# A change to a kernel

A Trainium2 kernel in raw Bass. Each change is traced through the code before it is run; then its result is given, and at the end why.

## The inputs

From the reference program:

~~~python
kernel_name = 'mk_recurrent_d2_jaxref_r8_5f2796'
~~~

The reference program's inputs, by name, type and shape:

~~~text
L0_attn_x: float32 [8, 512, 128]
L0_attn_down_w: float32 [128, 64]
L0_attn_down_b: float32 [64]
L0_attn_up_w: float32 [64, 128]
L0_attn_up_b: float32 [128]
L0_attn_norm1_w: float32 [64]
L0_attn_norm2_w: float32 [128]
L0_attn_qkv1_w: float32 [32, 96]
L0_attn_qkv1_b: float32 [96]
L0_attn_proj1_w: float32 [32, 32]
L0_attn_proj1_b: float32 [32]
L0_attn_rpb1: float32 [19, 8]
L0_attn_qkv2_w: float32 [32, 96]
L0_attn_qkv2_b: float32 [96]
L0_attn_proj2_w: float32 [32, 32]
L0_attn_proj2_b: float32 [32]
L0_attn_rpb2: float32 [39, 8]
L0_attn_ffn_w1: float32 [128, 256]
L0_attn_ffn_b1: float32 [256]
L0_attn_ffn_w2: float32 [256, 128]
L0_attn_ffn_b2: float32 [128]
L0_ffn_gate_w: float32 [8, 128]
L0_ffn_gate_b: float32 [8]
L0_ffn_w1: float32 [8, 256, 128]
L0_ffn_b1: float32 [8, 256]
L0_ffn_w3: float32 [8, 256, 128]
L0_ffn_b3: float32 [8, 256]
L0_ffn_w2: float32 [8, 128, 128]
L0_ffn_b2: float32 [8, 128]
L0_ffn_sw1: float32 [256, 128]
L0_ffn_sb1: float32 [256]
L0_ffn_sw3: float32 [256, 128]
L0_ffn_sb3: float32 [256]
L0_ffn_sw2: float32 [128, 128]
L0_ffn_sb2: float32 [128]
L1_attn_wq: float32 [128, 128]
L1_attn_wk: float32 [128, 128]
L1_attn_wv: float32 [128, 128]
L1_attn_wo: float32 [128, 128]
L1_attn_pope_bias: float32 [16, 8]
L1_ffn_ln_weight: float32 [128]
L1_ffn_router_w: float32 [128, 8]
L1_ffn_w1: float32 [8, 128, 352]
L1_ffn_w3: float32 [8, 128, 352]
L1_ffn_w2: float32 [8, 352, 128]
~~~

## The kernel

This version passes the check below. Parts that the changes do not touch are left out, as marked.

~~~python
from contextlib import ExitStack
import numpy as np
import concourse.bass as bass
from concourse import mybir
F32 = mybir.dt.float32
F32R = mybir.dt.float32r
ALU = mybir.AluOpType
ACT = mybir.ActivationFunctionType
AX = mybir.AxisListType
B, T, D = 8, 512, 128
FIRST = -1
NT = T // 128
E = 8
WIN = (10, 20)
SHIFT = (5, 10)
NWIN = (13, 7)
GRP = (WIN[0] * NWIN[0], WIN[1] * NWIN[1])
PADT = 520
XIT_W = SHIFT[1] + 4 * GRP[1]
CHUNKS = [(1, w, 1) for w in range(NWIN[1])] + [(0, 0, 5), (0, 5, 5), (0, 10, 3)]
CHUNK_AT = {5: (0, 2), 6: (2, 4), 7: (4, 6), 8: (6, 8), 9: (8, 10)}
WEXP_AT = (12, 13)
FRONT = 19
AHEAD = 2
OUT_AT = {4: 0, 8: 1, 12: 2, 16: 3}
TURN_AT = {6: 0, 10: 1, 14: 2, 17: 3}
S_AT = (0, NWIN[0] * WIN[0] ** 2)
S_W = S_AT[1] + NWIN[1] * WIN[1] ** 2
H1, HD1 = 16, 8
FF = 352
FCH = [(0, 128), (128, 128), (256, 96)]
NCH = len(FCH)
V_W = H1 * (HD1 + 1) + 32 - (HD1 + 1)
SMALL = 51
SETUP_H, SETUP_V, SETUP_P, SETUP_A = 4, 13, 41, 2
SETUP_W = SETUP_V + 2
CHUNKS_BY = 28
LEAD = 10
SROWS = 48
LIMIT, ALPHA = 7.0, 1.702
COUNTED = {
    "TensorE":
        "tp tp0 logits gpair lpair y cwt proj up ffn1 ffn2 qk v fh1 fh3 mpair y1 oq mt st pv wo "
        "f_tp down f_logits qkv S",
    "ScalarE":
        "evac evac0 lexp h3g h3l th ys ys1 cwT ppT sqs sqs0 gelu qabs qexp qln v_sb fth ex silu silu0 "
        "f_evac f_lexp qkv_sb wexp0 wexp1",
    "GpSimd":
        "rstd rstd0 lc xb emb_sin acc acc1 pstep f_rstd f_xb wsub1 wpv1",
    "VectorE":
        "stats xn lsub cw cw0 gused lused gg a x1 h h0 layer0 xrh mag "
        "emb_cos hi lo mx m2 fused oe ot out step "
        "f_stats f_xn f_lsub xi_sq xi prod S_sb wmax0 wmax1 wsub0 wsum0 wsum1 wpv0 wout0 wout1",
    "DMA":
        "stacked max_stacked",
    "all":
        "arrived",
}
def plan1():
    pairs, out, c = 2 * H1, [], 0
    for n in range(pairs + 1):
        upto = min(E * NCH, LEAD + (E * NCH - LEAD) * n // CHUNKS_BY)
        while c < upto:
            out.append(("chunk", c))
            if c % NCH == 1 and c > NCH:
                out.append(("down", c // NCH - 1))
            c += 1
            if c == E * NCH:
                out.append(("down", E - 1))
        if n < pairs:
            out.append(("max", n))
    return out
def ff_bank(c, s):
    return (4, 5, 7)[(2 * c + s) % 3]
def build(nc, A):
    ctx = ExitStack()
    with ctx:
        def sb(name, shape, dt=F32):
            return ctx.enter_context(nc.sbuf_tensor(name, shape, dt))
        sem = {n: ctx.enter_context(nc.semaphore(n)) for n in " ".join(COUNTED.values()).split()}
        numbers = sorted(s.num for s in sem.values())
        counted = range(numbers[0], numbers[-1] + 1)
        assert len(counted) == len(numbers)
        released = ctx.enter_context(nc.semaphore("released"))
        seen = ctx.enter_context(nc.semaphore("seen"))
        x_loaded = ctx.enter_context(nc.semaphore("x_loaded"))
        small_loaded = ctx.enter_context(nc.semaphore("small_loaded"))
        w0_loaded = ctx.enter_context(nc.semaphore("w0_loaded"))
        moe_loaded = ctx.enter_context(nc.semaphore("moe_loaded"))
        stage_loaded = ctx.enter_context(nc.semaphore("stage_loaded"))
        zeroed = ctx.enter_context(nc.semaphore("zeroed"))
        setup = ctx.enter_context(nc.semaphore("setup"))
        setup_pool = ctx.enter_context(nc.semaphore("setup_pool"))
        setup_act = ctx.enter_context(nc.semaphore("setup_act"))
        stacked, max_stacked, arrived = sem["stacked"], sem["max_stacked"], sem["arrived"]
        stored = ctx.enter_context(nc.semaphore("stored"))
        IDENT = sb("IDENT", [128, 128])
        HEADSUM = sb("HEADSUM", [128, 128])
        REV = sb("REV", [128, E])
        NHALF = sb("NHALF", [128, NT])
        DOWN = sb("DOWN", [128, 64])
        DOWNB = sb("DOWNB", [128, 64])
        N1W = sb("N1W", [64, 1])
        N2W = sb("N2W", [128, 1])
        WQKV = sb("WQKV", [64, 2, 96])
        QKVB = sb("QKVB", [128, 2, 3])
        PROJ = sb("PROJ", [128, 2, 4, 32])
        PROJB = sb("PROJB", [64, 1])
        UPW = sb("UPW", [64, 128])
        UPB = sb("UPB", [128, 128])
        RPB = [sb(f"RPB{r}", [128, 2 * WIN[r] - 1]) for r in range(2)]
        BIAS = [sb(f"BIAS{r}", [128, WIN[r], WIN[r]]) for r in range(2)]
        MASK = [sb(f"MASK{r}", [128, WIN[r], WIN[r]]) for r in range(2)]
# ... lines 114 to 117 left out
        GATEW = sb("GATEW", [128, E])
        GATEB = sb("GATEB", [128, E])
# ... lines 120 to 124 left out
        WATT = sb("WATT", [128, 4, 128])
        POPEB = sb("POPEB", [128, 1])
        TRIG = sb("TRIG", [128, 4, T])
        PB = sb("PB", [128, 6])
        LNW = sb("LNW", [128, 1])
        ROUTW = sb("ROUTW", [128, E])
        W1H = sb("W1H", [128, E, 2, FF], F32R)
        W1L = sb("W1L", [128, E, 2, FF], F32R)
        W1D = sb("W1D", [128, E, NCH, 128])
        XIN = sb("XIN", [128, NT, 128])
        STAT = sb("STAT", [128, NT, 6])
        MV = sb("MV", [128, NT, 2])
        VAR = sb("VAR", [128, NT])
        RSTD = sb("RSTD", [128, NT])
        SQ = sb("SQ", [128, NT])
        XA = sb("XA", [128, NT, 128])
        XNT = sb("XNT", [128, T])
        XI = sb("XI", [128, NT, 64])
        XIT = sb("XIT", [64, XIT_W])
        QKV = [sb(f"QKV{r}", [128, 3, GRP[r]]) for r in range(2)]
        SC = sb("SC", [128, 4096])
        WM = [sb(f"WM{r}", [128, GRP[r]]) for r in range(2)]
        WO = [sb(f"WO{r}", [128, GRP[r]]) for r in range(2)]
        X1 = sb("X1", [128, NT, 128])
        H = sb("H", [128, NT, 128])
        HT = sb("HT", [128, T])
        G = sb("G", [128, 2, 512])
        S0 = sb("S0", [128, NT, 128])
        RT = sb("RT", [128, 8, NT, E])
        RS = sb("RS", [128, 6, NT])
        CW = sb("CW", [128, NT, E])
        WORK = sb("WORK", [128, 1024 + S_W])
        ACC = sb("ACC", [128, NT, 128])
        XRH = sb("XRH", [128, T], F32R)
        XRL = sb("XRL", [128, T], F32R)
        QS = sb("QS", [128, 8, T], F32R)
        KS = sb("KS", [128, 8, T], F32R)
        V = sb("V", [128, NT, V_W])
        MX = sb("MX", [128, NT, H1])
        DEN = sb("DEN", [128, 4, 16])
        PS = ctx.enter_context(nc.psum_tensor("PS", [128, 8, 512], F32))
        A4 = WORK[:, 0:2048].rearrange("p (c n) -> p c n", c=4)
        A8 = WORK[:, 0:4096].rearrange("p (c n) -> p c n", c=8)
        AA, H3 = A4[:, 0:2, :], A4[:, 2:4, :]
        UL = WORK[:, 2048:4096].rearrange("p (c b n) -> p c b n", c=2, b=2)
        TH = WORK[:, 4096:5120].rearrange("p (c n) -> p c n", c=2)
        WS = WORK[:, 1024:1024 + S_W]
        PPT = HT[0:64, :]
        CWT = XA[0:E].rearrange("p t f -> p (t f)")
        XN = X1
        YS = S0
        EH = SC[:, 0:4 * T].rearrange("p (c n) -> p c n", c=4)
        M2 = G[0:H1]
        EF = UL.rearrange("p a b n -> p (a b) n")
        P = SC[:, 0:4096].rearrange("p (s a n) -> p s a n", s=2, a=4)
        STAGE = SC[:, 0:4 * 2 * FF].rearrange("p (e b f) -> p e b f", e=4, b=2)
        ntok = lambda ap: ap.rearrange("p (t f) -> p t f", t=NT)
        def bc(ap, shape, axis):
            return ap.unsqueeze(axis).to_broadcast(shape)
        def end_pass(eng, i, last=False):
            all_done(eng, i, last)
            eng.sem_inc(arrived, 1)
            eng.wait_ge(released, i + 2)
        def all_done(eng, i, last):
            if i is not FIRST:
                eng.wait_ge(sem["out"], 1)
            if not last:
                eng.wait_ge(sem["layer0"], 1)
        block = ctx.enter_context(nc.Block())
        @block.sync
        def _(sp):
# ... lines 196 to 200 left out
            def small(dst, src):
                sp.dma_start(dst, src).then_inc(small_loaded, 16)
                n[0] += 1
# ... lines 204 to 238 left out
            for c, (f, m) in enumerate(FCH):
                sp.dma_start(W1D[0:m, :, c, :], A["w2"][:, f:f + m, :].rearrange("e f d -> f e d")).then_inc(moe_loaded, 16)
            for half in range(2):
                if half:
# ... lines 243 to 245 left out
                sp.dma_start(STAGE[:, :, 1, :], A["w3"][es].rearrange("e d f -> d e f")).then_inc(stage_loaded, 16)
            def one_pass(i, last):
                if not last:
                    sp.dma_start(XIN[:], x_t[i + 1]).then_inc(x_loaded, 16)
                for part, src in (("hi", EH), ("lo", EF)):
                    sp.wait_ge(sem[part], 1)
                    for dst, first, blocks in ((QS, 0, (0, 0, 1)), (KS, 2, (0, 1, 0))):
                        for r, low in enumerate(blocks):
# ... lines 254 to 260 left out
                for par in range(2):
                    for part in range(2):
                        row = 64 * par + SROWS + part
                        sp.dma_start(QS[row:row + 1, :, :].bitcast(F32),
                                     M2[8 * par:8 * par + 8, part, :]).then_inc(max_stacked, 16)
                sp.wait_ge(sem["out"], 1)
                sp.dma_start(y_t[i], S0[:]).then_inc(stored, 16)
# ... lines 268 to 276 left out
        def _(pe):
            def signal(ins, name):
                ins.then_inc(sem[name], 1)
            def transposes(i, src, rows, bank, name="tp"):
                for t in range(NT):
                    ins = pe.transpose(PS[0:rows, bank, 128 * t:128 * t + 128], src[:, t, :], IDENT[:])
                signal(ins, name)
            def tok_matmul(bank, width, lhs, rhs, name):
                out = PS[:, bank, 0:NT * width].rearrange("p (t f) -> p t f", t=NT)
                for t in range(NT):
                    ins = pe.matmul(out[:, t, :], lhs[:, 128 * t:128 * t + 128], rhs, start=True, stop=True)
                signal(ins, name)
            def expert_pairs(k):
                for pair, ready, used in ((0, "gpair", "gused"), (1, "lpair", "lused")):
                    if k:
                        pe.wait_ge(sem[used], k)
                    for m in range(2):
                        ins = pe.matmul(PS[:, 2 * pair + m, :], W0[:, k, 2 * pair + m, :], XNT[:],
                                        start=True, stop=True)
                    signal(ins, ready)
            def layer0(i):
                for k in range(E + 3):
                    if k <= E and (k or i is FIRST):
                        expert_pairs(k)
                    if k >= 2:
# ... lines 302 to 308 left out
                        for t in range(NT):
                            out = PS[:, 6 + e % 2, 128 * t:128 * t + 128]
                            if shared:
                                pe.matmul(out, CWT[:, 128 * t:128 * t + 128], B0D[:], start=True, stop=False)
                            ins = pe.matmul(out, AA[:, e % 2, 128 * t:128 * t + 128], W0D[:, e, :],
                                            start=not shared, stop=True)
                        signal(ins, "y")
                    tail0(i, k)
# ... lines 317 to 322 left out
            def front(i, n):
                if n == 0:
                    pe.wait_ge(sem["f_xn"], 1)
                    transposes(i, XN, 128, 4, "f_tp")
                if n == 1:
                    pe.wait_ge(sem["f_evac"], 1)
                    for t in range(NT):
                        ins = pe.matmul(PS[:, 5, 256 + E * t:256 + E * t + E], XNT[:, 128 * t:128 * t + 128], GATEW[:],
                                        start=True, stop=True)
                    signal(ins, "f_logits")
                    tok_matmul(5, 64, XNT, DOWN[:], "down")
                if n == 3:
                    pe.wait_ge(sem["xi"], 1)
                    transposes(i, XI, 64, 4, "f_tp")
                if n == 4:
                    pe.wait_ge(sem["f_evac"], 2)
                    pe.wait_ge(sem["f_lsub"], 1)
                    for r in range(2):
                        for g in range(4):
                            for c in range(3):
                                a = SHIFT[r] + g * GRP[r]
                                ins = pe.matmul(PS[32 * g:32 * g + 32, 5 - r, c * GRP[r]:(c + 1) * GRP[r]],
                                                WQKV[:, r, 32 * c:32 * c + 32], XIT[:, a:a + GRP[r]],
                                                start=True, stop=True)
                        signal(ins, "qkv")
                if n - 1 in CHUNK_AT:
                    for c in range(*CHUNK_AT[n - 1]):
                        r, w, m = CHUNKS[c]
                        width = m * WIN[r] ** 2
                        pe.wait_ge(sem["prod"], c + 1)
                        if c >= 2:
                            pe.wait_ge(sem["S_sb"], c - 1)
                        else:
                            pe.wait_ge(sem["qkv_sb"], 2)
                        signal(pe.matmul(PS[:, 4 + c % 2, 0:width], HEADSUM[:], G[:, c % 2, 0:width],
                                         start=True, stop=True), "S")
            def tail0(i, k):
                if k == 1:
                    pe.wait_ge(sem["wout0"], 1)
                    pe.wait_ge(sem["wout1"], 1)
                    for r in range(2):
                        for g in range(4):
                            a = SHIFT[r] + g * GRP[r]
                            n = min(GRP[r], T - a)
                            out = PS[32 * r:32 * r + 32, 4, :]
                            ins = pe.matmul(out[:, a:a + n], PROJ[:, r, g, :], WO[r][:, 0:n], start=True, stop=True)
                        ins = pe.matmul(out[:, 0:SHIFT[r]], PROJ[:, r, 3, :],
                                        WO[r][:, PADT - a:PADT - a + SHIFT[r]], start=True, stop=True)
                    signal(ins, "proj")
                if k == 2:
                    pe.wait_ge(sem["ppT"], 1)
                    if i is not FIRST:
                        pe.wait_ge(sem["out"], 1)
                    tok_matmul(5, 128, PPT, UPW[:], "up")
                    pe.wait_ge(sem["cw0"], 1)
                    for t in range(NT):
                        ins = pe.transpose(PS[0:E, 7, 128 * t:128 * t + 128], CW[:, t, :], IDENT[:])
                    signal(ins, "cwt")
                if k == 5:
                    pe.wait_ge(sem["h0"], 1)
                    transposes(i, H, 128, 4, "tp0")
                if k == 6:
                    pe.wait_ge(sem["evac0"], 1)
                    for c in range(2):
                        signal(pe.matmul(PS[:, 5 - c, :], FW1[:, 128 * c:128 * c + 128], HT[:],
                                         start=True, stop=True), "ffn1")
            def scores_for_max(i, h, half):
                n = 2 * h + half
                if n >= 2:
                    pe.wait_ge(sem["mx"], n - 1)
                rows = slice(64 * (h % 2), 64 * (h % 2) + SROWS)
                for s in range(2):
                    t = 2 * half + s
                    ins = pe.matmul(PS[:, 2 * half + s, :], QS[rows, h // 2, 128 * t:128 * t + 128],
                                    KS[rows, h // 2, :], start=True, stop=True)
                signal(ins, "mpair")
            def ff_pair(i, c):
                e, (f, m) = c // NCH, FCH[c % NCH]
                for s in range(2):
                    if s == 0 and c >= 2:
                        pe.wait_ge(sem["fused"], c - 1)
                    if s == 1 and c:
                        pe.wait_ge(sem["fth"], c)
                    for n, (w, x) in enumerate(((W1H, XRH), (W1H, XRL), (W1L, XRH))):
                        ins = pe.matmul(PS[0:m, ff_bank(c, s), :], w[:, e, s, f:f + m], x[:], start=n == 0, stop=n == 2)
                    signal(ins, ("fh1", "fh3")[s])
            def ff_down(i, e):
                pe.wait_ge(sem["fused"], NCH * (e + 1))
                if e:
                    pe.wait_ge(sem["ys1"], e)
                for c, (f, m) in enumerate(FCH):
                    for t in range(NT):
                        ins = pe.matmul(PS[:, 6, 128 * t:128 * t + 128],
                                        A8[0:m, (NCH * e + c) % 8, 128 * t:128 * t + 128], W1D[0:m, e, c, :],
                                        start=c == 0 and t == 0, stop=c == NCH - 1 and t == NT - 1,
                                        skip_group_check=True)
                signal(ins, "y1")
            def layer1(i, last):
                pe.wait_ge(sem["xn"], 1)
                transposes(i, X1, 128, 0)
                pe.wait_ge(sem["evac"], 1)
                for n in range(2):
                    signal(pe.matmul(PS[:, 2 + n, :], WATT[:, n, :], XNT[:], start=True, stop=True), "qk")
                tok_matmul(0, 128, XNT, WATT[:, 2, :], "v")
                pe.wait_ge(sem["h"], 1)
                transposes(i, H, 128, 1)
                pe.wait_ge(sem["evac"], 2)
                tok_matmul(6, E, HT, ROUTW[:], "logits")
                pe.wait_ge(sem["xrh"], 2)
                for what, n in plan1():
                    if what == "chunk":
                        ff_pair(i, n)
                    elif what == "down":
                        if n == 0:
                            pe.wait_ge(sem["lsub"], 1)
                        ff_down(i, n)
                    else:
                        if n == 0:
# ... lines 441 to 443 left out
                pe.wait_ge(sem["mx"], 32)
                pe.wait_ge(sem["fused"], E * NCH)
                for t in range(NT):
                    ins = pe.transpose(PS[0:H1, 7, 128 * t:128 * t + 128], MX[:, t, :], IDENT[:])
                signal(ins, "mt")
                if not last:
                    for n in range(AHEAD):
                        front(i, n)
                pe.wait_ge(max_stacked, 16 * 4)
                for n in range(4 * NT + 2):
                    if n < 4 * NT:
                        k = n % NT
                        for half in range(2):
                            if n:
                                pe.wait_ge(sem["ex"], 2 * n - 1 + half)
                            for a in range(2 * half, 2 * half + 2):
                                h = n // NT * 4 + a
                                rows = slice(64 * (h % 2), 64 * (h % 2) + SROWS + 2)
                                ins = pe.matmul(PS[:, a, :], KS[rows, h // 2, 128 * k:128 * k + 128],
                                                QS[rows, h // 2, :], start=True, stop=True)
                            signal(ins, "st")
                    if 1 <= n <= 4 * NT:
# ... lines 466 to 469 left out
                        if n == 5:
                            pe.wait_ge(sem["ys1"], E)
                        if g >= 2 and k == 0:
                            pe.wait_ge(sem["ot"], g - 1)
                        for a in range(4):
# ... lines 475 to 478 left out
                    if n in TURN_AT:
# ... lines 480 to 484 left out
                        signal(ins, "oq")
                    if not last:
                        front(i, n + AHEAD)
                if not last:
                    expert_pairs(0)
                pe.wait_ge(sem["ot"], 4)
# ... lines 491 to 500 left out
            end_pass(pe, FIRST)
            pe.wait_ge(moe_loaded, 16 * NCH)
            pe.wait_ge(setup, SETUP_W)
            with pe.Fori(0, B - 1) as i:
                layer1(i, False)
                layer0(i)
                end_pass(pe, i)
            layer1(B - 1, True)
            end_pass(pe, B - 1, True)
        @block.scalar
        def _(act):
            def go(name, *a, **k):
                act.activation(*a, **k).then_inc(sem[name], 1)
# ... lines 514 to 518 left out
            def layer0(i):
                act.wait_ge(sem["wout0"], 1)
                act.wait_ge(sem["wout1"], 1)
                for k in range(E + 3):
                    if k <= E:
                        for s, (ready, used, done) in enumerate((("gpair", "gused", "h3g"), ("lpair", "lused", "h3l"))):
                            act.wait_ge(sem[ready], k + 1)
                            if k:
                                act.wait_ge(sem[used], k)
                            go(done, H3[:, s, :], PS[:, 2 * s + 1, :], ACT.Identity, bias=B0[:, k, 2 * s + 1:2 * s + 2])
                        act.wait_ge(sem["gg"], k + 1)
                        if k >= 2:
                            act.wait_ge(sem["a"], k - 1)
                        go("th", TH[:, k % 2, :], UL[:, k % 2, 0, :], ACT.Silu, scale=ALPHA)
                    if k >= 2:
# ... lines 534 to 537 left out
                        if e:
                            act.wait_ge(sem["acc"], e)
                        weighted(6 + e % 2, "ys", CW[:, :, e:e + 1] if e < E else None)
                    tail0(i, k)
                act.wait_ge(sem["acc"], E + 1)
                go("silu0", TH[:, 0, :], ACC[:].rearrange("p t f -> p (t f)"), ACT.Tanh, scale=0.5)
            def weighted(bank, name, gate):
                for t in range(NT):
                    ins = act.activation(YS[:, t, :], PS[:, bank, 128 * t:128 * t + 128], ACT.Copy,
                                         scale=1.0 / ALPHA if gate is None else gate[:, t, :])
                ins.then_inc(sem[name], 1)
            def front(i, n):
                if n == 0:
                    act.wait_ge(sem["f_tp"], 1)
                    go("f_evac", XNT[:], PS[:, 4, :], ACT.Copy)
                if n == 2:
                    act.wait_ge(sem["f_lsub"], 1)
                    go("f_lexp", RT[:, 1], RT[:, 0], ACT.Exp)
                if n == 3:
                    act.wait_ge(sem["f_tp"], 2)
                    act.activation(XIT[:, 0:T], PS[0:64, 4, :], ACT.Copy, scale=N1W[:, 0:1])
                    go("f_evac", XIT[:, PADT:PADT + SHIFT[1]], PS[0:64, 4, 0:SHIFT[1]], ACT.Copy, scale=N1W[:, 0:1])
                if n == 4:
                    for r in range(2):
                        act.wait_ge(sem["qkv"], r + 1)
                        for c in range(3):
                            ins = act.activation(QKV[r][:, c, :], PS[:, 5 - r, c * GRP[r]:(c + 1) * GRP[r]],
                                                 ACT.Identity, bias=QKVB[:, r, c:c + 1], scale=0.5 if c == 0 else 1.0)
                        ins.then_inc(sem["qkv_sb"], 1)
                if n in WEXP_AT:
                    r = WEXP_AT.index(n)
                    act.wait_ge(sem[f"wsub{r}"], 1)
                    s = WS[:, S_AT[r]:S_AT[r] + GRP[r] * WIN[r]]
                    go(f"wexp{r}", s, s, ACT.Exp)
            def tail0(i, k):
                if k == 1:
                    act.wait_ge(sem["proj"], 1)
                    if i is not FIRST:
                        act.wait_ge(sem["wo"], 1)
                    go("ppT", PPT, PS[0:64, 4, :], ACT.Identity, bias=PROJB[:, 0:1])
                if k == 2:
                    act.wait_ge(sem["cwt"], 1)
                    if i is not FIRST:
                        act.wait_ge(sem["out"], 1)
                    go("cwT", CWT, PS[0:E, 7, :], ACT.Copy, scale=ALPHA ** 2)
# ... lines 583 to 592 left out
            def square_sums(name):
                for t in range(NT):
                    ins = act.activation(H[:, t, :], X1[:, t, :], ACT.Square, accum_out=SQ[:, t:t + 1])
                ins.then_inc(sem[name], 1)
            def layer1(i, last):
                act.wait_ge(sem["xn"], 1)
                square_sums("sqs")
                act.wait_ge(sem["tp"], 1)
                go("evac", XNT[:], PS[:, 0, :], ACT.Copy)
                for n in range(2):
                    act.wait_ge(sem["qk"], n + 1)
                    go("qabs", AA[:, n, :], PS[:, 2 + n, :], ACT.Abs)
                act.wait_ge(sem["tp"], 2)
                go("evac", HT[:], PS[:, 1, :], ACT.Copy, scale=LNW[:, 0:1])
                for n in range(2):
                    act.wait_ge(sem["qabs"], n + 1)
                    go("qexp", AA[:, n, :], AA[:, n, :], ACT.Exp, scale=-1.0)
                act.wait_ge(sem["lsub"], 1)
                go("lexp", RT[:, 1], RT[:, 0], ACT.Exp)
                for n in range(2):
                    act.wait_ge(sem["qexp"], n + 1)
                    go("qln", AA[:, n, :], AA[:, n, :], ACT.Ln, bias=1.0)
                act.wait_ge(sem["v"], 1)
                heads = V[:, :, 0:H1 * (HD1 + 1)].rearrange("p t (h d) -> p t h d", h=H1)
                go("v_sb", heads[:, :, :, 0:HD1], PS[:, 0, :].rearrange("p (t h d) -> p t h d", t=NT, h=H1), ACT.Copy)
                for what, n in plan1():
                    if what == "chunk":
                        m = FCH[n % NCH][1]
                        act.wait_ge(sem["fh1"], n + 1)
                        if n >= 2:
                            act.wait_ge(sem["fused"], n - 1)
                        go("fth", TH[0:m, n % 2, :], PS[0:m, ff_bank(n, 0), :], ACT.Silu)
                    elif what == "down":
                        act.wait_ge(sem["y1"], n + 1)
                        if n == 0:
                            act.wait_ge(sem["cw"], 1)
                        if n:
                            act.wait_ge(sem["acc1"], n)
                        weighted(6, "ys1", CW[:, :, n:n + 1])
                if not last:
                    for n in range(AHEAD):
                        front(i, n)
                for n in range(4 * NT):
                    for half in range(2):
                        act.wait_ge(sem["st"], 2 * n + half + 1)
                        if n >= 2:
                            act.wait_ge(sem["pv"], n - 1)
                        go("ex", P[:, n % 2, 2 * half:2 * half + 2, :], PS[:, 2 * half:2 * half + 2, :], ACT.Exp,
                           scale=HD1 ** -0.5)
                    if not last:
                        front(i, n + AHEAD)
                act.wait_ge(sem["tp"], 3)
                go("evac", HT[:], PS[:, 7, :], ACT.Copy)
                act.wait_ge(sem["acc1"], E)
                go("silu", G[:, 0, :], ACC[:].rearrange("p t f -> p (t f)"), ACT.Tanh, scale=0.5)
            for n in range(FRONT):
                front(FIRST, n)
# ... lines 650 to 655 left out
            with act.Fori(0, B - 1) as i:
                layer1(i, False)
                layer0(i)
                end_pass(act, i)
            layer1(B - 1, True)
            end_pass(act, B - 1, True)
        @block.gpsimd
        def _(pool):
            n = [0]
            def init(ins):
                n[0] += 1
                ins.then_inc(setup_pool, 1)
                pool.wait_ge(setup_pool, n[0])
# ... lines 669 to 689 left out
            pool.wait_ge(setup, SETUP_V)
            done = {}
            def go(name, ins):
                done[name] = done.get(name, 0) + 1
                ins.then_inc(sem[name], 1)
                pool.wait_ge(sem[name], done[name])
            def rsqrt(i, src, scale, eps, name="rstd"):
                go("pstep", pool.tensor_scalar(VAR[:], src, scale, eps, ALU.mult, ALU.add))
                go(name, pool.tensor_tensor(RSTD[:], VAR[:], NHALF[:], ALU.pow))
            def layernorm_front(i):
                pool.wait_ge(sem["f_stats"], 1)
                rsqrt(i, MV[:, :, 1], 1.0, 1e-5, "f_rstd")
            def front(i):
                pool.wait_ge(sem["f_tp"], 1)
                go("f_xb", pool.tensor_tensor(X1[:], XN[:], bc(UPB[:], [128, NT, 128], 1), ALU.add))
                pool.wait_ge(sem["xi_sq"], 1)
                rsqrt(i, SQ[:], 1.0 / 64, 1e-6, "f_rstd")
                w = WIN[1]
                s = WS[:, S_AT[1]:S_AT[1] + GRP[1] * w].rearrange("p (n k) -> p n k", k=w)
                pool.wait_ge(sem["wmax1"], 1)
                go("wsub1", pool.tensor_tensor(s, s, bc(WM[1][:], [128, GRP[1], w], 2), ALU.subtract))
                pool.wait_ge(sem["wexp1"], 1)
                pool.wait_ge(sem["wsum1"], 1)
                s = s.rearrange("p (w q) k -> p w q k", q=w)
                v = QKV[1][:, 2, :].rearrange("p (w k) -> p w k", k=w)
                go("wpv1", pool.tensor_tensor(s, s, bc(v, [128, NWIN[1], w, w], 2), ALU.mult))
            def layer0(i):
                for k in range(E + 3):
                    if k <= E:
                        v = UL[:, k % 2, 1, :]
                        pool.wait_ge(sem["lused"], k + 1)
                        go("lc", pool.tensor_scalar(v, v, LIMIT, -LIMIT, ALU.min, ALU.max))
                    if k >= 2:
                        e = k - 2
# ... lines 724 to 726 left out
                        else:
                            if i is not FIRST:
                                pool.wait_ge(sem["out"], 1)
                            go("acc", pool.tensor_tensor(ACC[:], YS[:], bc(SB0D[:], [128, NT, 128], 1), ALU.add))
                    if k == 3:
                        pool.wait_ge(sem["sqs0"], 1)
                        rsqrt(i, SQ[:], 1.0 / 128, 1e-6, "rstd0")
                    if k == 5:
                        pool.wait_ge(sem["h0"], 1)
                        go("xb", pool.tensor_tensor(X1[:], X1[:], bc(FB2[:], [128, NT, 128], 1), ALU.add))
            def layer1(i, last):
                pool.wait_ge(sem["stats"], 1)
                rsqrt(i, MV[:, :, 1], 1.0, 1e-5)
                pool.wait_ge(sem["sqs"], 1)
                rsqrt(i, SQ[:], 1.0 / 128, 1e-5)
                for n in range(2):
                    pool.wait_ge(sem["mag"], n + 1)
                    go("emb_sin", pool.tensor_tensor(EF[:, 2 * n + 1, :], H3[:, n, :], TRIG[:, 2 * n + 1, :], ALU.mult))
                for e in range(E):
                    pool.wait_ge(sem["ys1"], e + 1)
                    if e:
                        go("acc1", pool.tensor_tensor(ACC[:], YS[:], ACC[:], ALU.add))
                    else:
                        go("acc1", pool.tensor_copy(ACC[:], YS[:]))
                    if e == 4 and not last:
                        layernorm_front(i)
                if not last:
                    front(i)
            def close(i, last=False):
                all_done(pool, i, last)
                pool.wait_ge(arrived, 4)
                pool.sem_clear(counted)
                pool.sem_inc(released, 1)
                done.clear()
            layernorm_front(FIRST)
            front(FIRST)
            layer0(FIRST)
            close(FIRST)
            with pool.Fori(0, B - 1) as i:
                layer1(i, False)
                layer0(i)
                close(i)
            layer1(B - 1, True)
            close(B - 1, True)
        @block.vector
        def _(dve):
            count = [0]
            def go(name, ins):
                ins.then_inc(sem[name], 1)
            def step(i, ins):
                count[0] += 1
                ins.then_inc(sem["step"], 1)
                dve.wait_ge(sem["step"], count[0])
            n = [0]
            def init(ins):
                n[0] += 1
                ins.then_inc(setup, 1)
                dve.wait_ge(setup, n[0])
            dve.wait_ge(small_loaded, 16 * SMALL)
            pi = float(np.pi)
            init(dve.tensor_scalar(PB[:, 0:1], POPEB[:], 0.0, -2.0 * pi, ALU.min, ALU.max))
            init(dve.tensor_scalar(PB[:, 1:2], PB[:, 0:1], pi, 0.5, ALU.add, ALU.mult))
            init(dve.scalar_tensor_tensor(PB[:, 2:3], PB[:, 1:2], -1.0, PB[:, 1:2], ALU.mult, ALU.min))
            init(dve.tensor_scalar(PB[:, 2:3], PB[:, 2:3], pi / 2, None, ALU.add))
            assert n[0] == SETUP_H
# ... lines 792 to 795 left out
            init(dve.tensor_scalar(PB[:, 2:3], PB[:, 0:1], -1.0, None, ALU.mult))
            for m, (first, second) in enumerate(((0, 0), (1, 2))):
                init(dve.tensor_scalar(TRIG[:, 2 + m, :], TRIG[:, m, :], PB[:, 1:2], None, ALU.mult))
                init(dve.scalar_tensor_tensor(TRIG[:, 2 + m, :], TRIG[:, 1 - m, :], PB[:, second:second + 1],
# ... lines 800 to 816 left out
            def routing_logits(i, pre, logits):
                dve.wait_ge(sem[pre + "logits"], 1)
                step(i, dve.tensor_reduce(RS[:, 0], logits, AX.X, ALU.max))
                go(pre + "lsub", dve.tensor_tensor(RT[:, 0], logits, bc(RS[:, 0], [128, NT, E], 2), ALU.subtract))
            def routing(i, name, biased, scale):
                routing_scores(i, biased)
                for pick in range(2):
                    routing_pick(i, biased, pick)
                routing_weights(i, name, scale)
            def routing_scores(i, biased):
                s4 = [128, NT, E]
                step(i, dve.tensor_reduce(RS[:, 1], RT[:, 1], AX.X, ALU.add))
                step(i, dve.reciprocal(RS[:, 2], RS[:, 1]))
                step(i, dve.tensor_tensor(RT[:, 1], RT[:, 1], bc(RS[:, 2], s4, 2), ALU.mult))
                if biased:
                    step(i, dve.tensor_tensor(RT[:, 2], RT[:, 1], bc(GATEB[:], s4, 1), ALU.add))
            def routing_pick(i, biased, pick):
                s4 = [128, NT, E]
                key = 5 if pick else 2 if biased else 1
                hot = RT[:, 3 + pick]
                step(i, dve.tensor_reduce(RS[:, 3], RT[:, key], AX.X, ALU.max))
                step(i, dve.tensor_tensor(hot, RT[:, key], bc(RS[:, 3], s4, 2), ALU.is_equal))
                step(i, dve.tensor_tensor(hot, hot, bc(REV[:], s4, 1), ALU.mult))
                step(i, dve.tensor_reduce(RS[:, 3], hot, AX.X, ALU.max))
                step(i, dve.tensor_tensor(hot, hot, bc(RS[:, 3], s4, 2), ALU.is_equal))
                if pick == 0:
                    step(i, dve.scalar_tensor_tensor(RT[:, 5], hot, -1e30, RT[:, key], ALU.mult, ALU.add))
            def routing_weights(i, name, scale):
                step(i, dve.tensor_tensor(RT[:, 6], RT[:, 3], RT[:, 4], ALU.add))
                go(name, dve.scalar_tensor_tensor(CW[:], RT[:, 6], scale, RT[:, 1], ALU.mult, ALU.mult))
                dve.wait_ge(sem[name], 1)
            def layer0(i):
                for k in range(E + 3):
                    if k <= E:
                        for s, (pair, h3, used) in enumerate((("gpair", "h3g", "gused"), ("lpair", "h3l", "lused"))):
                            dve.wait_ge(sem[pair], k + 1)
                            dve.wait_ge(sem[h3], k + 1)
# ... lines 854 to 858 left out
                        u = UL[:, k % 2, 0, :]
                        go("gg", dve.tensor_scalar(u, u, LIMIT, None, ALU.min))
                    if 1 <= k <= E + 1:
                        e = k - 1
# ... lines 863 to 877 left out
                dve.wait_ge(sem["layer0"], 1)
            def layernorm_front(i):
                dve.wait_ge(x_loaded, 16 * (i + 2))
                layernorm(i, "f_", XIN, XN)
            def window_scores(r):
                return WS[:, S_AT[r]:S_AT[r] + GRP[r] * WIN[r]].rearrange("p (n k) -> p n k", k=WIN[r])
            def window_max(i, r):
                w, lastw = WIN[r], (PADT // WIN[r] - 1) % NWIN[r]
                s = WS[96:128, S_AT[r] + lastw * w * w:S_AT[r] + (lastw + 1) * w * w]
                step(i, dve.tensor_tensor(s, s, MASK[r][96:128].rearrange("p q k -> p (q k)"), ALU.add))
                go(f"wmax{r}", dve.tensor_reduce(WM[r][:], window_scores(r), AX.X, ALU.max))
            def window_sum(i, r):
                dve.wait_ge(sem[f"wexp{r}"], 1)
                go(f"wsum{r}", dve.tensor_reduce(WM[r][:], window_scores(r), AX.X, ALU.add))
                dve.wait_ge(sem[f"wsum{r}"], 1)
                step(i, dve.reciprocal(WM[r][:], WM[r][:]))
            def window_out(i, r):
                dve.wait_ge(sem[f"wpv{r}"], 1)
                step(i, dve.tensor_reduce(WO[r][:], window_scores(r), AX.X, ALU.add))
                go(f"wout{r}", dve.tensor_tensor(WO[r][:], WO[r][:], WM[r][:], ALU.mult))
            def front(i, n):
                if n == 1:
                    dve.wait_ge(sem["down"], 1)
                    square = HT[:, 0:NT * 64].rearrange("p (t f) -> p t f", t=NT)
                    step(i, dve.tensor_tensor(XI[:], ntok(PS[:, 5, 0:256]), bc(DOWNB[:], [128, NT, 64], 1), ALU.add))
                    step(i, dve.tensor_tensor(square, XI[:], XI[:], ALU.mult))
                    go("xi_sq", dve.tensor_reduce(SQ[:], square, AX.X, ALU.add))
                    routing_logits(i, "f_", ntok(PS[:, 5, 256:256 + NT * E]))
                if n == 2:
                    dve.wait_ge(sem["f_rstd"], 2)
                    go("xi", dve.tensor_tensor(XI[:], XI[:], bc(RSTD[:], [128, NT, 64], 2), ALU.mult))
                if n in CHUNK_AT or n - 2 in CHUNK_AT:
                    if n == min(CHUNK_AT):
                        dve.wait_ge(sem["qkv_sb"], 2)
                        if i is not FIRST:
                            dve.wait_ge(max_stacked, 16 * 4)
                    for c in range(*CHUNK_AT.get(n - 2, (0, 0))):
                        r, w, m = CHUNKS[c]
                        a = WIN[r] ** 2
                        dve.wait_ge(sem["S"], c + 1)
                        dst = WS[:, S_AT[r] + w * a:S_AT[r] + (w + m) * a].rearrange("p (w a) -> p w a", w=m)
                        src = PS[:, 4 + c % 2, 0:m * a].rearrange("p (w a) -> p w a", w=m)
                        bias = BIAS[r][:].rearrange("p q k -> p (q k)")
                        go("S_sb", dve.tensor_tensor(dst, src, bc(bias, [128, m, a], 1), ALU.add))
                        dve.wait_ge(sem["S_sb"], c + 1)
                    for c in range(*CHUNK_AT.get(n, (0, 0))):
                        r, w, m = CHUNKS[c]
                        q, kk = (QKV[r][:, j, :].rearrange("p (w q) -> p w q", q=WIN[r])[:, w:w + m] for j in range(2))
                        full = [128, m, WIN[r], WIN[r]]
                        if c >= 2:
                            dve.wait_ge(sem["S"], c - 1)
                        dst = G[:, c % 2, 0:m * WIN[r] ** 2].rearrange("p (w q k) -> p w q k", w=m, q=WIN[r])
                        go("prod", dve.tensor_tensor(dst, bc(q, full, 3), bc(kk, full, 2), ALU.mult))
                if n == 10:
                    window_max(i, 1)
                if n == 11:
                    window_max(i, 0)
                    dve.wait_ge(sem["wmax0"], 1)
                    s = window_scores(0)
                    go("wsub0", dve.tensor_tensor(s, s, bc(WM[0][:], [128, GRP[0], WIN[0]], 2), ALU.subtract))
                if n == 13:
                    window_sum(i, 0)
                    s = window_scores(0).rearrange("p (w q) k -> p w q k", q=WIN[0])
                    v = QKV[0][:, 2, :].rearrange("p (w k) -> p w k", k=WIN[0])
                    go("wpv0", dve.tensor_tensor(s, s, bc(v, [128, NWIN[0], WIN[0], WIN[0]], 2), ALU.mult))
                    window_out(i, 0)
                if n == 14:
                    window_sum(i, 1)
                if n == 18:
                    window_out(i, 1)
            def tail0(i, k):
                if k == 0:
                    dve.wait_ge(sem["f_lexp"], 1)
                    if i is not FIRST:
                        dve.wait_ge(sem["ys1"], E)
                    routing(i, "cw0", True, 1.0 / ALPHA)
                if k == 2:
                    dve.wait_ge(sem["up"], 1)
                    go("x1", dve.tensor_tensor(X1[:], ntok(PS[:, 5, :]), X1[:], ALU.add))
                if k == 4:
                    dve.wait_ge(sem["x1"], 1)
                    dve.wait_ge(sem["rstd0"], 1)
                    go("h0", dve.tensor_tensor(H[:], X1[:], bc(RSTD[:], [128, NT, 128], 2), ALU.mult))
            def chunk(i, c):
                m = FCH[c % NCH][1]
                th = TH[0:m, c % 2, :]
                dve.wait_ge(sem["fh3"], c + 1)
                dve.wait_ge(sem["fth"], c + 1)
                if c == 4:
                    dve.wait_ge(stacked, 16 * 24)
                if c >= 8:
                    dve.wait_ge(sem["y1"], (c - 8) // NCH + 1)
                go("fused", dve.tensor_tensor(A8[0:m, c % 8, :], PS[0:m, ff_bank(c, 1), :], th, ALU.mult))
            def row_max(i, h, half):
                dve.wait_ge(sem["mpair"], 2 * h + half + 1)
                go("mx", dve.tensor_reduce(MX[:, 2 * half:2 * half + 2, 8 * (h % 2) + h // 2], PS[:, 2 * half:2 * half + 2, :], AX.X, ALU.max))
            def layer1(i, last):
                layernorm(i, "", XA, X1)
                dve.wait_ge(sem["xn"], 1)
                dve.wait_ge(sem["rstd"], 2)
                go("h", dve.tensor_tensor(H[:], X1[:], bc(RSTD[:], [128, NT, 128], 2), ALU.mult))
                dve.wait_ge(sem["evac"], 2)
                go("xrh", dve.tensor_copy(XRH[:], HT[:]))
                dve.wait_ge(sem["xrh"], 1)
                go("xrh", dve.tensor_tensor(XRL[:], HT[:], XRH[:].bitcast(F32), ALU.subtract))
                routing_logits(i, "", ntok(PS[:, 6, 0:NT * E]))
                for n in range(2):
                    dve.wait_ge(sem["qln"], n + 1)
                    go("mag", dve.scalar_tensor_tensor(H3[:, n, :], PS[:, 2 + n, :], 0.0, AA[:, n, :], ALU.max, ALU.add))
                for n in range(2):
                    dve.wait_ge(sem["mag"], n + 1)
                    go("emb_cos", dve.tensor_tensor(EF[:, 2 * n, :], H3[:, n, :], TRIG[:, 2 * n, :], ALU.mult))
                for what, n in plan1():
                    if what == "chunk":
                        chunk(i, n)
                        if n == 0:
                            dve.wait_ge(sem["emb_cos"], 2)
                            dve.wait_ge(sem["emb_sin"], 2)
                            go("hi", dve.tensor_copy(EH.bitcast(F32R), EF))
                        if n == 1:
                            dve.wait_ge(sem["hi"], 1)
                            go("lo", dve.tensor_tensor(EF, EF, EH, ALU.subtract))
                        if n == 2:
                            dve.wait_ge(sem["lexp"], 1)
                            routing_scores(i, False)
                            routing_pick(i, False, 0)
                        if n == 3:
                            routing_pick(i, False, 1)
                            routing_weights(i, "cw", 1.0)
                    elif what == "max":
                        row_max(i, n // 2, n % 2)
                        if n == 24 and not last:
                            layernorm_front(i)
                dve.wait_ge(sem["mt"], 1)
                go("m2", dve.tensor_scalar(M2[:, 0, :].bitcast(F32R), PS[0:H1, 7, :], -1.0, None, ALU.mult))
                dve.wait_ge(sem["m2"], 1)
                go("m2", dve.scalar_tensor_tensor(M2[:, 1, :].bitcast(F32R), PS[0:H1, 7, :], -1.0, M2[:, 0, :],
                                                  ALU.mult, ALU.subtract))
                if not last:
                    for n in range(AHEAD):
                        front(i, n)
                for n in range(4 * NT + 2):
                    if not last:
                        front(i, n + AHEAD)
                    if n in OUT_AT:
                        g = OUT_AT[n]
                        dve.wait_ge(sem["pv"], NT * (g + 1))
                        if g == 0:
                            dve.wait_ge(sem["y1"], E)
                        if g >= 2:
                            dve.wait_ge(sem["oq"], g - 1)
                        go("oe", dve.tensor_copy(A4[:, g % 2, :], PS[:, 7 - g % 2, :]))
                    if n in TURN_AT:
                        g = TURN_AT[n]
                        dve.wait_ge(sem["oq"], g + 1)
                        o = PS[:, 7 - g % 2, :].rearrange("p (t a r) -> p t a r", t=NT, a=4)
                        den = DEN[:, g, :].rearrange("p (t a) -> p t a", t=NT)
                        step(i, dve.reciprocal(den, o[:, :, :, HD1]))
                        dst = H[:].rearrange("p t (h d) -> p t h d", h=H1)[:, :, 4 * g:4 * g + 4]
                        go("ot", dve.tensor_tensor(dst, o[:, :, :, 0:HD1], bc(den, [128, NT, 4, HD1], 3), ALU.mult))
                dve.wait_ge(sem["silu"], 1)
                step(i, dve.scalar_tensor_tensor(ACC[:], ntok(G[:, 0, :]), 1.0, ACC[:], ALU.add, ALU.mult))
                dve.wait_ge(sem["wo"], 1)
                step(i, dve.scalar_tensor_tensor(ACC[:], ACC[:], 0.5, ntok(PS[:, 5, :]), ALU.mult, ALU.mult))
                go("out", dve.tensor_tensor(S0[:], ACC[:], XA[:], ALU.add))
            layernorm_front(FIRST)
            for n_front in range(FRONT):
                front(FIRST, n_front)
# ... lines 1046 to 1057 left out
            count[0] = 0
            layer1(B - 1, True)
            end_pass(dve, B - 1, True)
def kernel(**inputs):
    import concourse.bacc as bacc
# ... lines 1063 to 1079 left out
    arrays = {
# ... lines 1081 to 1083 left out
        "rev": np.tile(np.arange(E, 0, -1, dtype=np.float32), (128, 1)),
# ... lines 1085 to 1098 left out
    ins, aps = {}, {}
    for n, a in arrays.items():
        ins[f"in_{n}"] = dense(a)
        aps[n] = nc.dram_tensor(f"in_{n}", a.shape, mybir.dt.from_np(a.dtype), kind="ExternalInput").ap()
    aps["y"] = nc.dram_tensor("out_y", (B * T, D), F32, kind="ExternalOutput").ap()
    build(nc, aps)
    r = run_bass_kernel_spmd(nc, [ins], core_ids=[0])
    return r.results[0]["out_y"].reshape(B, T, D)
~~~

## The check

Each version is built for the chip and then run in the instruction-level simulator with its race detector on. The run must end, and the outputs must be finite and agree with the reference within bounds. A version can fail by a data race, a semaphore race, a deadlock, NaN or inf, wrong values, a read of memory that it has not written, or a refusal by the build. The simulator fills memory that was never written with NaN and refuses most reads of bytes that still belong to an earlier tile.

## Change 1, to the kernel above

~~~diff
--- before.py
+++ after.py
@@ -34,8 +34,9 @@
 SMALL = 51
 SETUP_H, SETUP_V, SETUP_P, SETUP_A = 4, 13, 41, 2
 SETUP_W = SETUP_V + 2
-CHUNKS_BY = 28
-LEAD = 10
+ITEMS = {"c": "chunk", "d": "down", "m": "max"}
+LEAD = "cccdcdcdcdcdc"
+PATTERN = "mcdmcdmmcd"
 SROWS = 48
 LIMIT, ALPHA = 7.0, 1.702
 COUNTED = {
@@ -57,18 +58,17 @@
         "arrived",
 }
 def plan1():
-    pairs, out, c = 2 * H1, [], 0
-    for n in range(pairs + 1):
-        upto = min(E * NCH, LEAD + (E * NCH - LEAD) * n // CHUNKS_BY)
-        while c < upto:
-            out.append(("chunk", c))
-            if c % NCH == 1 and c > NCH:
-                out.append(("down", c // NCH - 1))
-            c += 1
-            if c == E * NCH:
-                out.append(("down", E - 1))
-        if n < pairs:
-            out.append(("max", n))
+    out, done = [], {"chunk": 0, "down": 0, "max": 0}
+    limit = {"chunk": E * NCH, "down": E * NCH, "max": 2 * H1}
+    def emit(what):
+        if done[what] < limit[what] and (what != "down" or done["chunk"] > done["down"]):
+            out.append((what, done[what]))
+            done[what] += 1
+    for what in LEAD:
+        emit(ITEMS[what])
+    while done != limit:
+        for what in PATTERN:
+            emit(ITEMS[what])
     return out
 def ff_bank(c, s):
     return (4, 5, 7)[(2 * c + s) % 3]
@@ -406,16 +406,17 @@
                     for n, (w, x) in enumerate(((W1H, XRH), (W1H, XRL), (W1L, XRH))):
                         ins = pe.matmul(PS[0:m, ff_bank(c, s), :], w[:, e, s, f:f + m], x[:], start=n == 0, stop=n == 2)
                     signal(ins, ("fh1", "fh3")[s])
-            def ff_down(i, e):
-                pe.wait_ge(sem["fused"], NCH * (e + 1))
-                if e:
+            def ff_down(i, part):
+                e, c = divmod(part, NCH)
+                m = FCH[c][1]
+                pe.wait_ge(sem["fused"], part + 1)
+                if e and c == 0:
                     pe.wait_ge(sem["ys1"], e)
-                for c, (f, m) in enumerate(FCH):
-                    for t in range(NT):
-                        ins = pe.matmul(PS[:, 6, 128 * t:128 * t + 128],
-                                        A8[0:m, (NCH * e + c) % 8, 128 * t:128 * t + 128], W1D[0:m, e, c, :],
-                                        start=c == 0 and t == 0, stop=c == NCH - 1 and t == NT - 1,
-                                        skip_group_check=True)
+                for t in range(NT):
+                    ins = pe.matmul(PS[:, 6, 128 * t:128 * t + 128],
+                                    A8[0:m, part % 8, 128 * t:128 * t + 128], W1D[0:m, e, c, :],
+                                    start=c == 0 and t == 0, stop=c == NCH - 1 and t == NT - 1,
+                                    skip_group_check=True)
                 signal(ins, "y1")
             def layer1(i, last):
                 pe.wait_ge(sem["xn"], 1)
@@ -622,13 +623,14 @@
                         if n >= 2:
                             act.wait_ge(sem["fused"], n - 1)
                         go("fth", TH[0:m, n % 2, :], PS[0:m, ff_bank(n, 0), :], ACT.Silu)
-                    elif what == "down":
+                    elif what == "down" and n % NCH == NCH - 1:
+                        e = n // NCH
                         act.wait_ge(sem["y1"], n + 1)
-                        if n == 0:
+                        if e == 0:
                             act.wait_ge(sem["cw"], 1)
-                        if n:
-                            act.wait_ge(sem["acc1"], n)
-                        weighted(6, "ys1", CW[:, :, n:n + 1])
+                        if e:
+                            act.wait_ge(sem["acc1"], e)
+                        weighted(6, "ys1", CW[:, :, e:e + 1])
                 if not last:
                     for n in range(AHEAD):
                         front(i, n)
@@ -966,7 +968,7 @@
                 if c == 4:
                     dve.wait_ge(stacked, 16 * 24)
                 if c >= 8:
-                    dve.wait_ge(sem["y1"], (c - 8) // NCH + 1)
+                    dve.wait_ge(sem["y1"], c - 7)
                 go("fused", dve.tensor_tensor(A8[0:m, c % 8, :], PS[0:m, ff_bank(c, 1), :], th, ALU.mult))
             def row_max(i, h, half):
                 dve.wait_ge(sem["mpair"], 2 * h + half + 1)
@@ -1023,7 +1025,7 @@
                         g = OUT_AT[n]
                         dve.wait_ge(sem["pv"], NT * (g + 1))
                         if g == 0:
-                            dve.wait_ge(sem["y1"], E)
+                            dve.wait_ge(sem["y1"], E * NCH)
                         if g >= 2:
                             dve.wait_ge(sem["oq"], g - 1)
                         go("oe", dve.tensor_copy(A4[:, g % 2, :], PS[:, 7 - g % 2, :]))
~~~

### Trace

1. The hunks, in order.
   - Constants: `CHUNKS_BY = 28` and `LEAD = 10` go. `ITEMS`, a string `LEAD` and `PATTERN` come in.
   - `plan1`: new order of chunk, down and max items. There are now 24 down items instead of 8. PE, ACT and DVE all walk this list.
   - `ff_down`: one FF part per call. It touches bank 6, `A8[part % 8]`, `W1D`, waits on `fused` and `ys1`, and increments `y1` (now 24 in a pass).
   - ACT down: acts only at `n % NCH == NCH - 1`, with waits on `y1`, `cw` and `acc1`.
   - DVE `chunk`: waits `y1 >= c - 7`.
   - DVE at `OUT_AT`: waits `y1 >= E * NCH`.

2. The list, by hand. `LEAD = "cccdcdcdcdcdc"` gives c0 c1 c2 d0 c3 d1 c4 d2 c5 d3 c6 d4 c7. Trip t of `PATTERN` starts with max 4t, chunk 8+3t and down 5+3t.
   - Trip 0: m0 c8 d5 m1 c9 d6 m2 m3 c10 d7.
   - Trip 4: m16 c20 d17 m17 c21 d18 m18 m19 c22 d19.
   - Trip 5: m20 c23 d20 m21 d21 m22 m23 d22.
   - Trip 6: m24 d23 m25 m26 m27.
   - Trip 7: m28 to m31.

   The guard `done["chunk"] > done["down"]` never blocks an item wrongly, and `done != limit` ends the loop. The list is complete, with 24, 24 and 32 items.

3. Are the A8 slots safe? Chunk c writes slot c % 8, last read by down part c-8. The wait `y1 >= c - 7` means that parts 0 to c-8 are complete. c8 needs d0, and c23 needs `y1 >= 16`, which is d15. PE has issued d19 before c23. This is closed by `dve.wait_ge(sem["y1"], c - 7)`.

4. Is the bank 6 accumulation intact now that other matmuls sit between its parts? The start flag is set only at c == 0, t == 0, and it clears the bits of the whole bank in the written quadrants. The t = 1..3 writes of part 0 then overwrite, and parts 1 and 2 add. The Trainium skill gives those zero-region and bit rules. The interleaved pairs use `ff_bank` banks 4, 5 and 7, and the max pairs use banks 0 to 3, so bank 6's bits stay. K = m rows match `A8[0:m]` and `W1D[0:m]`. The next expert's part 0 waits `ys1 >= e`, so ACT has read the bank. This holds.

5. Is the early routing order sound? ACT at d2 waits `y1 >= 3` and `cw >= 1`. DVE signals `cw` after chunk 3, and chunk 3 needs fth 4, which ACT gives before d2, and fh3 4, which PE gives before d2. DVE needs `lexp`, which ACT issued before the plan. There is no cycle. DVE chunk 4 still waits `stacked` for 16 * 24 before overwriting EF at WORK 2048, and SP needs only `hi` and `lo` from chunks 0 and 1.

6. Is max 0 safe before c8 instead of after c9? The PE waits at n == 0 are left out (lines 441 to 443). From the printed lines, ACT's `v_sb` read of bank 0 precedes fth 0 in ACT's strict FIFO, and c7's s = 1 waits `fth >= 7`. DVE's `mag` reads of banks 2 and 3 precede the fused increments that PE already waited for. Nothing printed breaks here.

7. Does the simple PE, ACT and DVE cycle stay live in a middle trip? In trip 2 PE's c14 waits `fused >= 13` and `fth >= 14`, while DVE's chunk 12 needs `y1 >= 5`, long issued. d11 waits `fused >= 12`, below the issued chunks. This part is free of a cycle.

8. Pool is the fourth party. Its loop in layer1 does `pool.wait_ge(sem["ys1"], e + 1)`, then acc1, and then `if e == 4 and not last: layernorm_front(i)`. That call begins with `pool.wait_ge(sem["f_stats"], 1)`. The fifth `acc1` comes before this wait and the sixth after it. On DVE the matching `layernorm_front(i)` runs only after `row_max` for `n == 24`. So the sixth `acc1` requires DVE to pass m24, which requires `mpair >= 25`.

9. Who waits for the sixth `acc1`? ACT reaches d20, where n % 3 == 2 and e = 6. It waits `y1 >= 21`, which is met, and then `act.wait_ge(sem["acc1"], e)` with e = 6. ACT stops until Pool finishes e = 5, so ys1 stays at 6.

10. Can PE still issue m24? After c23, d20 and m21 comes d21: `divmod(21, 3)` is (7, 0), so `if e and c == 0` holds and PE executes `pe.wait_ge(sem["ys1"], 7)`. The seventh ys1 is ACT's e = 6 item from step 9. PE has issued m0 to m21, so mpair is at most 22. DVE finishes m21 and stops at m22, waiting for `mpair >= 23`. It cannot reach m24.

11. The cycle is closed: PE d21 waits for ACT ys1 7. ACT waits for Pool acc1 6. Pool waits for `f_stats`. DVE waits for PE's mpair 23 on its way to the layernorm after m24. Could `f_stats` be left over from the FIRST pass? It belongs to the counted semaphores, and `close` runs `pool.sem_clear(counted)` before `released`. Could ACT have passed through an earlier increment? Pool is the only printed source of acc1, one increment per e. The body of `layernorm` is partly left out, but its DVE call for the next pass stands behind m24 either way.

12. Did the old order avoid this? Its upto was 10 + n // 2. Down 6 came after chunk 22, at n = 26, and down 7 at n = 28. Both stood behind max 24, so f_stats was reachable before ACT's e = 6 and PE's `ys1 >= 7`. The new list puts them in front of it, so the constant 24 no longer fits.

13. Remaining places. DVE's `y1 >= 24` at OUT_AT matches 8 * 3 increments and protects the A4 slots. `ys1` still totals 8, matching PE's `ys1 >= E` wait at n == 5. Both close.

14. Weighing. The slot, bank and count changes hold. The four-engine cycle of steps 8 to 11 is met on the first trip of the Fori body, where `last` is False, and does not depend on timing. No printed line shows an earlier race. The forecast is that the run stops in a deadlock around down part 21.

Verdict before the run: it deadlocks (chance of passing: 3 in 100).

### Result

The version deadlocked.

~~~text
DeadlockException: Deadlock detected!
simulate(): machine quiescent with 49 timeline(s) still parked — deadlock:
  core 0 I-159: parked on SemWait { wait: SyncWait { sync_type: semaphore, id: 184, ant_name: Some("m2"), wait_mode: sem_ge_imm, wait_value: Some(2), wait_reg: None }, receive_overhead_ns: 0 }
  core 0 I-2314: parked on SemWait { wait: SyncWait { sync_type: semaphore, id: 159, ant_name: Some("acc1"), wait_mode: sem_ge_imm, wait_value: Some(6), wait_reg: None }, receive_overhead_ns: 8 }
  core 0 I-3056: parked on SemWait { wait: SyncWait { sync_type: semaphore, id: 190, ant_name: Some("f_stats"), wait_mode: sem_ge_imm, wait_value: Some(1), wait_reg: None }, receive_overhead_ns: 35 }
  core 0 I-3725: parked on SemWait { wait: SyncWait { sync_type: semaphore, id: 115, ant_name: Some("mpair"), wait_mode: sem_ge_imm, wait_value: Some(23), wait_reg: None }, receive_overhead_ns: 7 }
[cut]
~~~

## Trying a fix

Steps 8 to 11 found it: `acc1` 6 is ACT's wait, `f_stats` 1 Pool's, `mpair` 23 DVE's; the message is cut before PE's. Pool must give its sixth `acc1` before waiting for `f_stats`. Moving Pool's call one expert later supplies this and keeps the new list.

~~~diff
--- before.py
+++ after.py
@@ -751,5 +751,5 @@
                     else:
                         go("acc1", pool.tensor_copy(ACC[:], YS[:]))
-                    if e == 4 and not last:
+                    if e == 5 and not last:
                         layernorm_front(i)
                 if not last:
~~~

The sixth `acc1` now precedes `f_stats`, so ACT gives `ys1` 7, PE passes d21 and reaches m24, and DVE supplies `f_stats`. ACT may wait for `acc1` 7 meanwhile, but d22, m24 and d23 need no eighth `ys1`. Pool's sixth part needs only d17, issued before m24. No buffer or count changes. The remaining risk is a race in the early downs or max 0, hidden by the deadlock, with some waits left out; it looks small. Chance of passing: 88 in 100.

The patched version passed the check.

The pass confirms that putting the sixth `acc1` before Pool's wait breaks the cycle, and that no hidden race shows in this check; the patched version was not run on a chip. The patch cures the fault and keeps the list. Pool's `layernorm_front` now follows the sixth `acc1`, and so the sixth `ys1`. Another place is DVE's `n == 24`: 21 would put the call behind maxima that PE issues before d21. That was not run. A much smaller number may not do, since Pool serves the call only after its fifth `acc1`, and the body of `layernorm` is partly left out.

## Why change 1 failed

The rule comes from the code: no engine may stand at a wait whose increment lies, through the other engines, behind that same wait. What protected these lines before was the order of the list: the last two downs stood behind the maximum to which DVE's `layernorm_front` is tied. A chip would hang too: these are plain semaphore waits that nothing can satisfy, though that is not run.

The trace in hindsight. The forecast was right. Steps 8 to 11 decided it, and they hold. The message prints three of the four waits with the values of the trace; PE's is not in the printed part.

Step 6 rested partly on left-out PE lines, and step 11 partly on the body of `layernorm`. The deadlock settles the doubt in step 11 about a leftover `f_stats`. The patched version keeps the new list and passed, so the simulator found no fault in the bank and slot orders of steps 3, 4 and 6. No second fault appeared.

To carry over. When a shared work list is reordered, find every side task hooked to an item number on one engine and to a different count on another. Then walk the new list to see that no engine needs what follows the hook before the hooked item is reached.
